# A change to a kernel

A Trainium2 kernel in Tile. Each change is traced through the code before it is run; then its result is given, and at the end why.

## The inputs

From the reference program:

~~~python
kernel_name = 'mk_cond_resid_d1_seqx_r2_c37050'
_drawn_inputs = setup_inputs
def setup_inputs(seed: int=0):
    np.random.seed(seed)
    _w = jnp.asarray
    def _rec_inputs():
        import jax
        import jax.numpy as jnp
        _rk = jax.random.key(seed)
        x = 7.22e-05 + 1 * jax.random.normal(jax.random.fold_in(_rk, 1), (8, 512, 1024), jnp.float32)
        _lenS = 512 - jax.random.randint(jax.random.fold_in(_rk, 7), (8,), 0, max(1, 512 // 4) + 1, jnp.int32)
        _lenS2 = 512 - jax.random.randint(jax.random.fold_in(_rk, 8), (8,), 0, max(1, 512 // 4) + 1, jnp.int32)
        cond_2048 = jax.random.bernoulli(jax.random.fold_in(_rk, 11), 0.5063, (8, 1024)).astype(jnp.float32)
        return (x, cond_2048)
    x, cond_2048 = _rec_inputs()
    def _L0_cond_setup():
        import jax, jax.numpy as jnp
        import numpy as np
        NH = 8
        NEG = -1e+30
        key = jax.random.key(seed)
        k1, k2, k3, k4 = jax.random.split(key, 4)
        B, D, T = (4, 512, 1024)
        x = jax.random.normal(k1, (B, D, T), dtype=jnp.float32)
        mask = jax.random.randint(k2, (B, T), 0, 2).astype(jnp.float32)
        lim = float(np.sqrt(6.0 / (D + D)))
        Wq = jax.random.uniform(k3, (D, D), dtype=jnp.float32, minval=-lim, maxval=lim)
        Wo = jax.random.uniform(k4, (D, D), dtype=jnp.float32, minval=-lim, maxval=lim)
        return {'x': x, 'mask': mask, 'Wq': Wq, 'Wo': Wo}
    _L0_cond_all = _L0_cond_setup()
    _L0_cond_in = {k: v for k, v in _L0_cond_all.items() if k in ('Wq', 'Wo')}
    del _L0_cond_all
    return {'x': x, 'cond_2048': cond_2048, 'L0_cond_Wq': _L0_cond_in['Wq'], 'L0_cond_Wo': _L0_cond_in['Wo']}
def setup_inputs(seed=0):
    import zlib
    import numpy as np
    out = dict(_drawn_inputs(seed))
    spreads = {}
    factors = {}
    for name, (base, spread) in spreads.items():
        noise = np.random.default_rng([zlib.crc32(name.encode()), seed]).standard_normal(out[name].shape)
        drawn = base * np.exp(spread * noise) if base else spread * noise
        out[name] = jnp.asarray(drawn.astype(out[name].dtype))
    for name, factor in factors.items():
        out[name] = (out[name] * factor).astype(out[name].dtype)
    return out
~~~

## The kernel

This version passes the check below. Parts that the changes do not touch are left out, as marked.

~~~python
import math
from collections import deque
from contextlib import ExitStack
import concourse.bass as bass
import concourse.tile as tile
from concourse import mybir
from concourse.masks import make_identity
from concourse._compat import with_exitstack
F32 = mybir.dt.float32
I32 = mybir.dt.int32
AF = mybir.ActivationFunctionType
ALU = mybir.AluOpType
AX = mybir.AxisListType
PSUM = bass.MemoryType.PSUM
DRAM = bass.MemoryType.DRAM
NH = 8
NEG = -1e30
# ... lines 18 to 23 stand in the diff
    B, D, T = x.shape
    P = 128
    DK = D // NH
    SCALE = 1.0 / math.sqrt(DK)
    ND = D // P
    NT = T // P
    NB = 512
    NN = T // NB
    G = NB // P
    A = P // Q
    sb = ctx.enter_context(tc.tile_pool(name="gsb", bufs=2))
    ps = ctx.enter_context(tc.tile_pool(name="gps", bufs=2, space=PSUM))
    dr = ctx.enter_context(tc.tile_pool(name="gdr", bufs=2, space=DRAM))
    def bank(name):
        return ps.tile([P, NB], F32, tag="t", name=name, bufs=4)
    xs, cqs, ncs, npens = {}, {}, {}, {}
    def load_batch(b):
        xs[b] = []
        for c in range(ND):
            xt = sb.tile([P, T], F32, tag="x", name=f"x_{b}_{c}", bufs=ND)
            nc.sync.dma_start(xt, x[b, c * P : (c + 1) * P, :])
            xs[b].append(xt)
    def load_mask(b):
        cq = sb.tile([P, NT], F32, tag="cq", name=f"cq_{b}")
        with nc.allow_non_contiguous_dma(reason="a column of the mask"):
            nc.sync.dma_start(cq, mask[b].rearrange("(t p) -> p t", p=P))
        n = sb.tile([P, NB], F32, tag="nc", name=f"nc_{b}")
        for r in range(2):
            nc.sync.dma_start(
                n[r * DK : (r + 1) * DK, :],
                mask[b, r * NB : (r + 1) * NB].partition_broadcast(DK),
            )
        nc.gpsimd.tensor_scalar(n, n, -SCALE, None, ALU.mult)
        npen = sb.tile([P, T], F32, tag="npen", name=f"npen_{b}")
        nc.sync.dma_start(npen, mask[b].partition_broadcast(P))
        nc.gpsimd.tensor_scalar(npen, npen, -1.0, NEG, ALU.add, ALU.mult)
        cqs[b], ncs[b], npens[b] = cq, n, npen
    q2s, k2s, v4s = {}, {}, {}
    def prep_tasks(b, pr):
        nm = f"{b}_{pr}"
        qT = sb.tile([P, T], F32, tag="qT", name=f"qT_{nm}", bufs=1)
        def project(n):
            cols = slice(n * NB, (n + 1) * NB)
            pq = bank(f"pq_{nm}_{n}")
            for dc in range(ND):
                nc.tensor.matmul(
                    pq,
                    wqT[:, dc, pr * P : (pr + 1) * P],
                    xs[b][dc][:, cols],
                    start=(dc == 0),
                    stop=(dc == ND - 1),
                )
            nc.scalar.copy(qT[:, cols], pq)
            if n < NN - 1:
                return
            for h in range(2):
                rows = slice(h * DK, (h + 1) * DK)
                q2 = sb.tile([P, T], F32, tag="q2", name=f"q2_{nm}_{h}", bufs=3)
                nc.sync.dma_start(q2[0:DK, :], qT[rows, :])
                nc.sync.dma_start(q2[DK:P, 0:NB], qT[rows, NB:T])
                nc.sync.dma_start(q2[DK:P, NB:T], qT[rows, 0:NB])
                k2 = sb.tile([P, NB], F32, tag="k2", name=f"k2_{nm}_{h}", bufs=3)
                nc.gpsimd.tensor_tensor(k2, q2[:, 0:NB], ncs[b], ALU.mult)
                q2s[b, pr, h], k2s[b, pr, h] = q2, k2
        def values():
            v = sb.tile([P, T], F32, tag="v", name=f"v_{nm}", bufs=1)
            nc.vector.transpose(
                v.rearrange("p (j b) -> p b j", j=Q), qT.rearrange("p (b j) -> p b j", j=Q)
            )
            vds[b, pr] = dr.tile([P, T], F32, tag="vd", name=f"vd_{nm}", bufs=3)
            nc.sync.dma_start(vds[b, pr], v)
        return [lambda n=n: project(n) for n in range(NN)] + [values]
    vds = {}
    def spread(b, pr, h):
        if (b, pr) not in vds:
            return
        v4 = sb.tile([P, DK, T // Q], F32, tag="v4", name=f"v4_{b}_{pr}_{h}", bufs=2)
        for a in range(A):
            nc.sync.dma_start(
                v4[a * Q : (a + 1) * Q, :, :].rearrange("i (d j) b -> i d (j b)", d=2),
                vds[b, pr][h * DK : (h + 1) * DK, :].rearrange("(d i) n -> i d n", i=Q),
            )
        v4s[b, pr, h] = v4
    es, rs, sums, ris, tes, rbs, cTs, avs = {}, {}, {}, {}, {}, {}, {}, {}
    def scores(u):
        b, pr, h, c = u
        nm = "%d_%d_%d_%d" % u
        q2, k2 = q2s[b, pr, h], k2s[b, pr, h]
        s = ps.tile([P, T], F32, tag="s", name=f"s_{nm}")
        for r in range(2):
            at = (c * P + r * NB) % T
            nc.tensor.matmul(
                s[:, r * NB : (r + 1) * NB],
                q2[r * DK : (r + 1) * DK, at : at + P],
                k2[r * DK : (r + 1) * DK, :],
                start=True,
                stop=True,
            )
        if c == 0:
            sums[b, pr, h] = sb.tile([P, NT], F32, tag="sum", name=f"sum_{nm}")
            rs[b, pr, h] = sb.tile([P, T // Q, NT, Q], F32, tag="r", name=f"r_{nm}")
        e = sb.tile([P, T], F32, tag="e", name=f"e_{nm}", bufs=3)
        least = sb.tile([P, 1], F32, tag="least", name=f"least_{nm}", bufs=4)
        nc.vector.tensor_tensor_reduce(
            e, s, npens[b], cqs[b][:, c : c + 1], BIG, ALU.add, ALU.min, least
        )
        nc.scalar.activation(
            e, e, AF.Exp, bias=least, scale=-1.0, accum_out=sums[b, pr, h][:, c : c + 1]
        )
        es[u] = e
    def turn(u):
        b, pr, h, c = u
        nc.vector.transpose(
            rs[b, pr, h][:, :, c, :], es.pop(u).rearrange("p (b j) -> p b j", j=Q)
        )
    def invert(head):
        ris[head] = sb.tile([P, NT], F32, tag="ri", name="ri_%d_%d_%d" % head)
        nc.vector.reciprocal(ris[head], sums.pop(head))
    def shares(head):
        b, pr, h = head
        nm = "%d_%d_%d" % head
        ri = ris.pop(head)
        pt = bank(f"pr_{nm}")
# ... lines 147 to 151 left out
        if h == 0:
            rbs[b, pr] = sb.tile([P, T], F32, tag="rb", name=f"rb_{nm}", bufs=1)
# ... lines 154 to 157 left out
    def attend(head, part):
        b, pr, h = head
        nm = "%d_%d_%d" % head
        v4, r = v4s[head], rs[head]
        if part == 0:
            avs[head] = [bank(f"av_{nm}_{a}") for a in range(A)]
        av = avs[head]
# ... lines 165 to 175 left out
        if part == 0:
            return
        rows = slice(h * DK, (h + 1) * DK)
        if h == 0:
            tes[b, pr] = [
                sb.tile([P, NT, A, Q], F32, tag=f"te{m}", name=f"te{m}_{nm}", bufs=1)
                for m in range(2)
            ]
            cTs[b, pr] = [
                sb.tile([P, NB], F32, tag="cT", name=f"cT_{nm}_{n}", bufs=10) for n in range(NN)
            ]
        te = tes[b, pr]
        for a in range(A):
            for m in range(2):
                nc.scalar.copy(
                    te[m][rows, :, a, :],
                    av[a][m * DK : (m + 1) * DK, 0 : NT * Q].rearrange("p (c j) -> p c j", j=Q),
                )
        del avs[head], rs[head]
        flat = [te[m].rearrange("p c a j -> p (c a j)") for m in range(2)]
        for n in range(NN):
            cols = slice(n * NB, (n + 1) * NB)
            nc.gpsimd.tensor_tensor(
                flat[0][rows, cols], flat[0][rows, cols], flat[1][rows, cols], ALU.add
            )
            nc.gpsimd.tensor_tensor(
                cTs[b, pr][n][rows, :], flat[0][rows, cols], rbs[b, pr][rows, cols], ALU.mult
            )
        if h == 1 and pr == ND - 1:
            outs.extend(lambda ec=ec, n=n: output(b, ec, n) for n in range(NN) for ec in range(ND))
    def output(b, ec, n):
        nm = f"{b}_{ec}_{n}"
        cols = slice(n * NB, (n + 1) * NB)
        xr = sb.tile([P, NB], F32, tag="xr", name=f"xr_{nm}")
        nc.sync.dma_start(xr, x[b, ec * P : (ec + 1) * P, cols])
        po = bank(f"po_{nm}")
        for dc in range(ND):
            nc.tensor.matmul(
                po,
                woT[:, dc, ec * P : (ec + 1) * P],
                cTs[b, dc][n],
                start=(dc == 0),
                stop=(dc == ND - 1),
            )
        o = sb.tile([P, NB], F32, tag="o", name=f"o_{nm}")
        nc.scalar.copy(o, po)
        nc.gpsimd.tensor_tensor(o, o, xr, ALU.add)
        nc.gpsimd.dma_start(out[b, ec * P : (ec + 1) * P, cols], o)
    order = [(b, pr) for b in range(B) for pr in range(ND)]
    heads = [(b, pr, h) for b, pr in order for h in range(2)]
    preps, outs = deque(), deque()
    with tc.manual_schedule():
        load_batch(0)
        load_mask(0)
        for task in prep_tasks(*order[0]):
            task()
        for h in range(2):
            spread(*order[0], h)
        last = None
        for i in range(len(heads) + 1):
            head = heads[i] if i < len(heads) else None
            before = heads[i - 1] if i else None
            if head:
                b, pr, h = head
                if h == 0:
                    nxt = order.index((b, pr)) + 1
                    if nxt < len(order):
                        preps.extend(prep_tasks(*order[nxt]))
                elif pr == ND - 2 and b + 1 < B:
                    load_batch(b + 1)
                    load_mask(b + 1)
            for s in range(NT // 2):
                for c in (2 * s, 2 * s + 1):
                    if head:
                        scores((*head, c))
                    if last:
                        turn(last)
                        if last[3] == NT - 1:
                            invert(last[:3])
                    last = (*head, c) if head else None
                if s in (1, 2) and before:
                    attend(before, s - 1)
                    if s == 2 and order.index(before[:2]) + 1 < len(order):
                        spread(*order[order.index(before[:2]) + 1], before[2])
                if s in (0, 3):
                    if preps:
                        preps.popleft()()
                    if outs and not (head and head[2] == 0):
                        outs.popleft()()
                if s == 0 and before:
                    shares(before)
# ... lines 267 to 273 stand in the diff
    DK = D // NH
    SCALE = 1.0 / math.sqrt(DK)
    ND = D // P
    NT = T // P
    NB = 512
    NN = T // NB
# ... lines 280 to 306 stand in the diff
            for d in range(ND):
# ... lines 308 to 325 stand in the diff
            out_offset=bass.IndirectOffsetOnAxis(ap=place[:, b, i : i + 1], axis=0),
            in_=xt,
            in_offset=None,
        )
        if i % G == G - 1:
            for d in range(ND):
# ... lines 332 to 343 stand in the diff
                pt[:, d * n : (d + 1) * n], xin[:n, d * P : (d + 1) * P], ident[:n, :n]
            )
# ... lines 346 to 361 stand in the diff
            nc.tensor.matmul(
                pq[:, :KH],
                wqT[:, d, pr * P : (pr + 1) * P],
                xcs[b][:, d, cols],
                start=(d == 0),
# ... lines 367 to 437 stand in the diff
        for a in range(A):
            nc.sync.dma_start(
                row[:, :, a, :].rearrange("h c j -> (h c) j"), rt[a * Q : a * Q + 2 * NC, :]
            )
        rb = sb.tile([P, W], F32, tag="rb", name=f"rb_{b}_{pr}")
        for h in range(2):
            nc.sync.dma_start(
                rb[h * DK : (h + 1) * DK, :],
# ... lines 446 to 481 stand in the diff
            ods[b] = dr.tile([NK, D], F32, tag="od", name=f"od_{b}")
        po = bank(f"po_{b}_{i}")
        for pr in range(ND):
            nc.tensor.matmul(
                po[:n, :],
                cTs[b, pr][:, i * P : i * P + n],
                woT[:, pr, :],
# ... lines 489 to 580 stand in the diff
    tc: tile.TileContext,
    x: bass.AP,
    mask: bass.AP,
    wq: bass.AP,
    wo: bass.AP,
    out: bass.AP,
):
    nc = tc.nc
    B, D, T = x.shape
    P = 128
    ND = D // P
    NT = T // P
    NB = 512
    const = ctx.enter_context(tc.tile_pool(name="const", bufs=1))
    ident = const.tile([P, P], F32, name="ident")
    make_identity(nc, ident)
    wqT = const.tile([P, ND, D], F32, name="wqT")
    woT = const.tile([P, ND, D], F32, name="woT")
    kept = const.tile([P, B], F32, name="kept")
# ... lines 600 to 605 stand in the diff
        m = sb.tile([P, B, NT], F32, name="m")
        with nc.allow_non_contiguous_dma(reason="the mask by tokens"):
            nc.sync.dma_start(m, mask.rearrange("b (c p) -> p b c", p=P))
        for w, wT, nm in ((wq, wqT, "wq"), (wo, woT, "wo")):
            wn = sb.tile([P, ND, D], F32, name=f"{nm}_n")
            nc.sync.dma_start(wn, w.rearrange("(c p) d -> p c d", p=P))
            for d in range(ND):
                pt = ps.tile([P, NB], F32, tag="t", name=f"{nm}_t{d}")
                for e in range(ND):
                    nc.tensor.transpose(
                        pt[:, e * P : (e + 1) * P], wn[:, e, d * P : (d + 1) * P], ident
                    )
                nc.scalar.copy(wT[:, d, :], pt)
        ones = sb.tile([P, P], F32, name="ones")
        nc.gpsimd.memset(ones, 1.0)
        earlier = sb.tile([P, P], F32, name="earlier")
        nc.gpsimd.affine_select(
            earlier,
            ones,
            pattern=[[1, P]],
            compare_op=ALU.is_gt,
            fill=0.0,
            base=0,
            channel_multiplier=-1,
        )
        token = sb.tile([P, NT], F32, name="token")
        nc.gpsimd.iota(
            token,
            pattern=[[P, NT]],
            base=0,
            channel_multiplier=1,
            allow_small_or_imprecise_dtypes=True,
        )
        cols = m.rearrange("p b c -> p (b c)")
        odd = sb.tile([P, B * NT], F32, name="odd")
        nc.vector.tensor_tensor(odd, cols, cols, ALU.mult)
        nc.vector.tensor_tensor(odd, odd, cols, ALU.not_equal)
        counts = ps.tile([P, 3, B, NT], F32, tag="n", name="counts", bufs=1)
        for i, (left, right) in enumerate(((earlier, cols), (ones, cols), (ones, odd))):
# ... lines 645 to 647 left out
        pos = sb.tile([P, B, NT], F32, name="pos")
        nc.vector.tensor_copy(pos, counts[:, 0, :, :])
        nc.vector.memset(kept, 0.0)
        for c in range(NT):
            nc.vector.tensor_tensor(pos[:, :, c], pos[:, :, c], kept, ALU.add)
            nc.vector.tensor_tensor(kept, kept, counts[:, 1, :, c], ALU.add)
        behind = sb.tile([P, B, NT], F32, name="behind")
        at = sb.tile([P, B, NT], F32, name="at")
        for b in range(B):
            nc.vector.tensor_tensor(behind[:, b, :], token, pos[:, b, :], ALU.subtract)
            nc.vector.tensor_scalar(
                behind[:, b, :], behind[:, b, :], kept[:, b : b + 1], None, ALU.add
            )
        nc.vector.tensor_tensor(at, pos, behind, ALU.subtract)
        nc.vector.tensor_tensor(at, at, m, ALU.mult)
        nc.vector.tensor_tensor(at, at, behind, ALU.add)
        nc.vector.tensor_copy(place, at)
        nc.vector.tensor_scalar(at, pos, float(1 - NK), None, ALU.add)
        nc.vector.tensor_tensor(at, at, m, ALU.mult)
        nc.vector.tensor_scalar(at, at, float(NK - 1), None, ALU.add)
        nc.vector.tensor_copy(origin, at)
        most = sb.tile([P, 2], F32, name="most")
        nc.vector.tensor_reduce(most[:, 0:1], kept, axis=AX.X, op=ALU.max)
        nc.vector.tensor_reduce(
            most[:, 1:2], counts[:, 2, :, :].rearrange("p b c -> p (b c)"), axis=AX.X, op=ALU.add
        )
        nc.vector.tensor_scalar(most[:, 1:2], most[:, 1:2], float(T), None, ALU.mult)
# ... lines 675 to 684 stand in the diff
def kernel(**inputs):
    import numpy as _np
    import concourse.bacc as _bacc
    import concourse.tile as _tile
    from concourse import mybir as _mybir
    from concourse.bass_utils import run_bass_kernel_spmd as _run
    nc = _bacc.Bacc("TRN2", target_bir_lowering=False, num_devices=1)
    arrays, args = {}, []
    for name in _INS:
        a = _np.ascontiguousarray(inputs[name])
        arrays[f"in_{name}_dram"] = a
        args.append(nc.dram_tensor(f"in_{name}_dram", a.shape, _mybir.dt.from_np(a.dtype), kind="ExternalInput").ap())
    for i, (shape, dtype) in enumerate(_OUTS):
        dt = _mybir.dt.from_np(_np.dtype(dtype))
        args.append(nc.dram_tensor(f"out_{i}_dram", shape, dt, kind="ExternalOutput").ap())
    with _tile.TileContext(nc) as tc:
        kernel_body(tc, *args)
    r = _run(nc, [arrays], core_ids=[0])
    got = tuple(r.results[0][f"out_{i}_dram"] for i in range(len(_OUTS)))
    return got[0]
~~~

## The check

Each version is built for the chip and then run in the instruction-level simulator with its race detector on. The run must end, and the outputs must be finite and agree with the reference within bounds. A version can fail by a data race, a semaphore race, a deadlock, NaN or inf, wrong values, a read of memory that it has not written, or a refusal by the build. The simulator fills memory that was never written with NaN and refuses most reads of bytes that still belong to an earlier tile. Tile gives a tile its slot at its first write; tiles of one tag take their slots in the order in which the code first writes them, while other ready work may be reordered; a deadlock over slots is found when the kernel is built.

## Change 1, to the kernel above

~~~diff
--- before.py
+++ after.py
@@ -18,6 +18,7 @@
 BIG = 3.0e38
 Q = 32
 NK = 576
+TINY = 1e-26
 @with_exitstack
 def attention_of_all_tokens(ctx, tc, x, mask, out, ident, wqT, woT):
     nc = tc.nc
@@ -267,7 +268,7 @@
         while outs:
             outs.popleft()()
 @with_exitstack
-def attention_of_kept_tokens(ctx, tc, x, out, ident, wqT, woT, kept, place, origin):
+def attention_of_kept_tokens(ctx, tc, x, out, ident, wqT, woT, kept, place, origin, flag):
     nc = tc.nc
     B, D, T = x.shape
     P = 128
@@ -280,27 +281,46 @@
     G = NB // P
     A = P // Q
     KH = NK // 2
-    KB = NK // Q
     sizes = [min(P, NK - c * P) for c in range(-(-NK // P))]
     NC = len(sizes)
+    LAST = NC - 1
+    assert sizes[LAST] == DK == P // 2
     W = NC * P
     sb = ctx.enter_context(tc.tile_pool(name="fsb", bufs=2))
-    ps = ctx.enter_context(tc.tile_pool(name="fps", bufs=1, space=PSUM))
+    ps = ctx.enter_context(tc.tile_pool(name="fps", bufs=2, space=PSUM))
     dr = ctx.enter_context(tc.tile_pool(name="fdr", bufs=2, space=DRAM))
     keep = ctx.enter_context(tc.tile_pool(name="keep", bufs=1))
     count = keep.tile([P, NK], F32, name="count")
     nc.gpsimd.iota(
         count, pattern=[[1, NK]], base=0, channel_multiplier=0, allow_small_or_imprecise_dtypes=True
     )
+    key = keep.tile([P, NC], F32, name="key")
+    nc.gpsimd.iota(
+        key, pattern=[[P, NC]], base=0, channel_multiplier=1, allow_small_or_imprecise_dtypes=True
+    )
+    nc.vector.tensor_scalar(key[DK:P, LAST:NC], key[DK:P, LAST:NC], float(-DK), None, ALU.add)
+    pads = keep.tile([P, B, NC], F32, name="pads")
+    for b in range(B):
+        nc.vector.tensor_scalar(pads[:, b, :], key, kept[:, b : b + 1], None, ALU.is_ge)
+    pens = keep.tile([P, B, NC], F32, name="pens")
+    nc.vector.tensor_scalar(pens, pads, NEG, None, ALU.mult)
+    halves = keep.tile([P, P], F32, name="halves")
+    for r in range(2):
+        rows = slice(r * DK, (r + 1) * DK)
+        for k in range(2):
+            nc.vector.tensor_copy(halves[rows, k * DK : (k + 1) * DK], ident[rows, rows])
+    nscale = keep.tile([1, P], F32, name="nscale")
+    nc.vector.memset(nscale, -SCALE)
+    low = keep.tile([P, 2, NC], F32, name="low")
+    nc.vector.memset(low, 1.0)
     sums, ris = [], []
     for i in range(2):
         sums.append(keep.tile([P, 2, NC], F32, name=f"sums_{i}"))
         ris.append(keep.tile([P, Q], F32, name=f"ris_{i}"))
-        nc.gpsimd.memset(sums[i], 1.0)
         nc.gpsimd.memset(ris[i], 1.0)
     def bank(name):
-        return ps.tile([P, NB], F32, tag="t", name=name, bufs=4)
-    xs, xbars, xds, xcs, npens = {}, {}, {}, {}, {}
+        return ps.tile([P, NB], F32, tag="t", name=name)
+    xs, xbars, xds, xins, xcs, valids = {}, {}, {}, {}, {}, {}
     def load_batch(b):
         xs[b] = {}
         for r in range(NN):
@@ -308,18 +328,23 @@
                 t = sb.tile([P, NB], F32, tag="x", name=f"x_{b}_{d}_{r}", bufs=NN * ND)
                 nc.sync.dma_start(t, x[b, d * P : (d + 1) * P, r * NB : (r + 1) * NB])
                 xs[b][d, r] = t
-        xbars[b] = sb.tile([P, ND, NN], F32, tag="xbar", name=f"xbar_{b}")
-        npens[b] = sb.tile([P, NK], F32, tag="npen", name=f"npen_{b}")
-        nc.gpsimd.tensor_scalar(
-            npens[b], count, kept[:, b : b + 1], NEG / SCALE, ALU.is_ge, ALU.mult
-        )
-        xds[b] = dr.tile([T, D], F32, tag="xd", name=f"xd_{b}")
+    def queries_of(b):
+        valid = sb.tile([P, NK], F32, tag="valid", name=f"valid_{b}")
+        nc.gpsimd.tensor_scalar(valid, count, kept[:, b : b + 1], None, ALU.is_lt)
+        part = sb.tile([P, KH], F32, tag="part", name=f"part_{b}")
+        for r in range(2):
+            rows = slice(r * DK, (r + 1) * DK)
+            nc.gpsimd.tensor_copy(part[rows, :], valid[rows, r * KH : (r + 1) * KH])
+        valids[b] = valid, part
     def sort(b, i):
         r, at = divmod(i * P, NB)
         pt = bank(f"xt_{b}_{i}")
         for d in range(ND):
             nc.tensor.transpose(pt[:, d * P : (d + 1) * P], xs[b][d, r][:, at : at + P], ident)
-        xt = sb.tile([P, D], F32, tag="xt", name=f"xt_{b}_{i}")
+        if i == 0:
+            xds[b] = dr.tile([T, D], F32, tag="xd", name=f"xd_{b}")
+            xbars[b] = sb.tile([P, ND, NN], F32, tag="xbar", name=f"xbar_{b}")
+        xt = sb.tile([P, D], F32, tag="xt", name=f"xt_{b}_{i}", bufs=4)
         nc.scalar.copy(xt, pt)
         nc.gpsimd.indirect_dma_start(
             out=xds[b],
@@ -332,12 +357,17 @@
                 nc.vector.tensor_reduce(
                     xbars[b][:, d, r : r + 1], xs[b][d, r], axis=AX.X, op=ALU.add
                 )
+    def load_rows(b):
+        xins[b] = []
+        for i, n in enumerate(sizes):
+            xin = sb.tile([P, D], F32, tag="xin", name=f"xin_{b}_{i}", bufs=NC)
+            nc.sync.dma_start(xin[:n, :], xds[b][i * P : i * P + n, :])
+            xins[b].append(xin)
     def collect(b, i):
         n = sizes[i]
         if i == 0:
-            xcs[b] = sb.tile([P, ND, NK], F32, tag="xc", name=f"xc_{b}")
-        xin = sb.tile([P, D], F32, tag="xin", name=f"xin_{b}_{i}", bufs=3)
-        nc.sync.dma_start(xin[:n, :], xds[b][i * P : i * P + n, :])
+            xcs[b] = sb.tile([P, ND, NK], F32, tag="xc", name=f"xc_{b}", bufs=1)
+        xin = xins[b][i]
         pt = bank(f"xc_{b}_{i}")
         for d in range(ND):
             nc.tensor.transpose(
@@ -346,16 +376,17 @@
         nc.scalar.copy(
             xcs[b][:, :, i * P : i * P + n], pt[:, : ND * n].rearrange("p (d n) -> p d n", d=ND)
         )
-        if i == NC - 1:
+        if i == LAST:
             mean = sb.tile([P, ND], F32, tag="mean", name=f"mean_{b}")
             nc.vector.tensor_tensor(mean, xbars[b][:, :, 0], xbars[b][:, :, 1], ALU.add)
             nc.vector.tensor_scalar(xcs[b][:, :, NK - 1], mean, 1.0 / T, None, ALU.mult)
-    qTs, v4s = {}, {}
-    def project(b, pr, hf):
+    qTs, vs, tops, biases = {}, {}, {}, {}
+    def project(pair, hf):
+        b, pr = pair
         nm = f"{b}_{pr}"
         if hf == 0:
-            qTs[b, pr] = sb.tile([P, NK], F32, tag="qT", name=f"qT_{nm}", bufs=3)
-        qT = qTs[b, pr]
+            qTs[pair] = sb.tile([P, W], F32, tag="qT", name=f"qT_{nm}", bufs=4)
+        qT = qTs[pair]
         cols = slice(hf * KH, (hf + 1) * KH)
         pq = bank(f"pq_{nm}_{hf}")
         for d in range(ND):
@@ -367,71 +398,123 @@
                 stop=(d == ND - 1),
             )
         nc.scalar.copy(qT[:, cols], pq[:, :KH])
-        if hf == 0:
-            return
-        v = sb.tile([P, NK], F32, tag="v", name=f"v_{nm}", bufs=1)
-        nc.vector.transpose(
-            v.rearrange("p (j k) -> p k j", j=Q), qT.rearrange("p (k j) -> p k j", j=Q)
-        )
-        vd = dr.tile([P, NK], F32, tag="vd", name=f"vd_{nm}")
-        nc.sync.dma_start(vd, v)
-        v4 = sb.tile([P, 2, DK, KB], F32, tag="v4", name=f"v4_{nm}")
-        for a in range(A):
-            nc.sync.dma_start(
-                v4[a * Q : (a + 1) * Q, :, :, :].rearrange("i h (g j) k -> i (h g) (j k)", j=Q),
-                vd.rearrange("(g i) n -> i g n", i=Q),
-            )
-        v4s[b, pr] = v4
-    es, rs, rbs, cTs = {}, {}, {}, {}
+        if hf == 1:
+            nc.gpsimd.tensor_copy(qT[:, NK:W], qT[:, NK - DK : NK])
+    def values(pair):
+        nm = "%d_%d" % pair
+        qT = qTs[pair]
+        v = sb.tile([P, NC, P], F32, tag="v", name=f"v_{nm}", bufs=4)
+        for at, n in ((0, LAST), (LAST, 1)):
+            pt = bank(f"v_{nm}_{at}")
+            for i in range(n):
+                c = at + i
+                nc.tensor.transpose(
+                    pt[:, i * P : (i + 1) * P], qT[:, c * P : (c + 1) * P], ident
+                )
+            nc.vector.tensor_copy(
+                v[:, at : at + n, :], pt[:, : n * P].rearrange("p (c d) -> p c d", d=P)
+            )
+        vs[pair] = v
+        sq = sb.tile([P, NC, P], F32, tag="sq", name=f"sq_{nm}", bufs=1)
+        nc.gpsimd.tensor_tensor(sq, v, v, ALU.mult)
+        lengths = sb.tile([P, 2 * NC], F32, tag="len", name=f"len_{nm}")
+        nc.vector.tensor_reduce(
+            lengths,
+            sq.rearrange("p c (h d) -> p (c h) d", h=2),
+            axis=AX.X,
+            op=ALU.add,
+        )
+        tops[pair] = sb.tile([P, 1], F32, tag="top", name=f"top_{nm}")
+        nc.vector.tensor_reduce(tops[pair], lengths, axis=AX.X, op=ALU.max)
+    def longest(pair):
+        nm = "%d_%d" % pair
+        pt = bank(f"top_{nm}")
+        nc.tensor.transpose(pt[:1, :P], tops[pair], ident)
+        tops[pair] = sb.tile([1, 1], F32, tag="top1", name=f"top1_{nm}")
+        nc.vector.tensor_reduce(tops[pair], pt[:1, :P], axis=AX.X, op=ALU.max)
+    def bias_of(pair):
+        b, pr = pair
+        pt = bank(f"bias_{b}_{pr}")
+        nc.tensor.matmul(pt[:, 0:1], nscale, tops.pop(pair), start=True, stop=True)
+        m = sb.tile([P, 1], F32, tag="m", name=f"m_{b}_{pr}")
+        nc.vector.tensor_copy(m, pt[:, 0:1])
+        biases[pair] = sb.tile([P, NC], F32, tag="bias", name=f"bias_{b}_{pr}")
+        nc.vector.tensor_scalar(biases[pair], pens[:, b, :], m, None, ALU.add)
+    es, avs, rbs, cTs = {}, {}, {}, {}
     def scores(pair, c):
+        qT, nm = qTs[pair], "%d_%d_%d" % (*pair, c)
+        heads = [slice(h * DK, (h + 1) * DK) for h in range(2)]
+        keys = slice(c * P, c * P + sizes[c])
+        if c < LAST:
+            e = sb.tile([P, 2, 2, KH], F32, tag="e", name=f"e_{nm}", bufs=6)
+        else:
+            e = sb.tile([P, 1, 2, KH], F32, tag="el", name=f"el_{nm}")
+            s = ps.tile([P, 2, NB], F32, tag="s", name=f"s_{nm}")
+        for hf in range(2):
+            queries = slice(hf * KH, (hf + 1) * KH)
+            to = slice(0, P)
+            if c < LAST:
+                s = ps.tile([P, 2, NB], F32, tag="s", name=f"s_{nm}_{hf}")
+            else:
+                to = slice(hf * DK, (hf + 1) * DK)
+            for h in range(2):
+                nc.tensor.matmul(
+                    s[to, h, :KH], qT[heads[h], keys], qT[heads[h], queries], start=True, stop=True
+                )
+            if c < LAST or hf == 1:
+                nc.scalar.activation(
+                    e[:, hf if c < LAST else 0, :, :],
+                    s[:, :, :KH],
+                    AF.Exp,
+                    bias=biases[pair][:, c : c + 1],
+                    scale=SCALE,
+                )
+        es[pair, c] = e
+    def add_up(pair, c):
         b, pr = pair
-        qT, n = qTs[pair], sizes[c]
-        nm = f"{b}_{pr}_{c}"
-        s = [ps.tile([P, 2, NB], F32, tag=f"s{h}", name=f"s{h}_{nm}") for h in range(2)]
-        for hf in range(2):
-            for h in range(2):
-                rows = slice(h * DK, (h + 1) * DK)
-                nc.tensor.matmul(
-                    s[h][:n, hf, :KH],
-                    qT[rows, c * P : c * P + n],
-                    qT[rows, hf * KH : (hf + 1) * KH],
-                    start=True,
-                    stop=True,
-                )
-        if c == 0:
-            rs[pair] = sb.tile([P, 2, KB, NC, Q], F32, tag="r", name=f"r_{nm}")
-        acc = sums[pr % 2]
+        valid, part = valids[b]
+        e = es[pair, c]
         for h in range(2):
-            e = sb.tile([P, NK], F32, tag="e", name=f"e{h}_{nm}", bufs=5)
-            least = sb.tile([P, 1], F32, tag="least", name=f"least{h}_{nm}", bufs=6)
+            junk = sb.tile([P, NK], F32, tag="junk", name=f"junk_{b}_{pr}_{c}_{h}", bufs=1)
+            n = NK if c < LAST else KH
             nc.vector.tensor_tensor_reduce(
-                e[:n, :].rearrange("p (f k) -> p f k", f=2),
-                s[h][:n, :, :KH],
-                npens[b][:n, :].rearrange("p (f k) -> p f k", f=2),
-                -SCALE,
-                BIG,
+                junk[:, :n].rearrange("p (f k) -> p f k", k=KH),
+                e[:, :, h, :],
+                (valid if c < LAST else part).rearrange("p (f k) -> p f k", k=KH),
+                1.0,
+                0.0,
+                ALU.mult,
                 ALU.add,
-                ALU.min,
-                least[:n, :],
-            )
-            nc.scalar.activation(
-                e[:n, :],
-                e[:n, :],
-                AF.Exp,
-                bias=least[:n, :],
-                scale=-1.0,
-                accum_out=acc[:n, h, c : c + 1],
-            )
-            es[pair, c, h] = e
-    def turn(pair, c, h):
-        n = sizes[c]
-        nc.vector.transpose(
-            rs[pair][:n, h, :, c, :], es.pop((pair, c, h))[:n, :].rearrange("p (k j) -> p k j", j=Q)
-        )
+                sums[pr % 2][:, h, c : c + 1],
+            )
+    def attend(pair):
+        nm = "%d_%d" % pair
+        v = vs.pop(pair)
+        av = ps.tile([P, 2, NB], F32, tag="av", name=f"av_{nm}", bufs=1)
+        for c in range(NC):
+            e = es[pair, c]
+            for hf in range(2):
+                for h in range(2):
+                    head = slice(h * DK, (h + 1) * DK)
+                    keys = slice(0, P) if c < LAST else slice(hf * DK, (hf + 1) * DK)
+                    nc.tensor.matmul(
+                        av[head, hf, :KH],
+                        v[keys, c, head],
+                        e[keys, hf if c < LAST else 0, h, :],
+                        start=(c == 0),
+                        stop=(c == LAST),
+                    )
+        avs[pair] = av
     def invert(pair):
         b, pr = pair
-        ri = ris[pr % 2]
-        nc.vector.reciprocal(ri[:, : 2 * NC], sums[pr % 2].rearrange("p h c -> p (h c)"))
+        acc, ri = sums[pr % 2], ris[pr % 2]
+        pt = bank(f"half_{b}_{pr}")
+        nc.tensor.matmul(pt[:, 0:2], halves, acc[:, :, LAST], start=True, stop=True)
+        nc.vector.tensor_copy(acc[:, :, LAST], pt[:, 0:2])
+        for h in range(2):
+            nc.vector.tensor_tensor(acc[:, h, :], acc[:, h, :], pads[:, b, :], ALU.add)
+        nc.vector.tensor_tensor(low, low, acc, ALU.min)
+        nc.vector.reciprocal(ri[:, : 2 * NC], acc.rearrange("p h c -> p (h c)"))
         rt = sb.tile([P, Q], F32, tag="rt", name=f"rt_{b}_{pr}")
         nc.vector.transpose(rt, ri)
         row = dr.tile([2, NC, A, Q], F32, tag="row", name=f"row_{b}_{pr}")
@@ -446,36 +529,19 @@
                 row[h].rearrange("c a j -> (c a j)").partition_broadcast(DK),
             )
         rbs[pair] = rb
-    def attend(pair):
-        b, pr = pair
-        v4, r = v4s.pop(pair), rs.pop(pair)
-        av = [bank(f"av_{b}_{pr}_{a}") for a in range(A)]
-        chunks = [sum(n > a * Q for n in sizes) for a in range(A)]
-        for k in range(KB):
-            for h in range(2):
-                for a in range(A):
-                    quad = slice(a * Q, (a + 1) * Q)
-                    nc.tensor.matmul(
-                        av[a][h * DK : (h + 1) * DK, : chunks[a] * Q],
-                        v4[quad, h, :, k],
-                        r[quad, h, k, : chunks[a], :].rearrange("p c j -> p (c j)"),
-                        start=(k == 0),
-                        stop=(k == KB - 1),
-                    )
-        cT = sb.tile([P, W], F32, tag="cT", name=f"cT_{b}_{pr}", bufs=ND + 3)
-        rb4 = rbs.pop(pair).rearrange("p (c a j) -> p c a j", a=A, j=Q)
-        cT4 = cT.rearrange("p (c a j) -> p c a j", a=A, j=Q)
-        for a in range(A):
-            m = chunks[a]
-            nc.vector.tensor_tensor(
-                cT4[:, :m, a, :],
-                av[a][:, : m * Q].rearrange("p (c j) -> p c j", j=Q),
-                rb4[:, :m, a, :],
-                ALU.mult,
-            )
+    def contexts(pair):
+        cT = sb.tile([P, NK], F32, tag="cT", name="cT_%d_%d" % pair, bufs=ND + 3)
+        av, rb = avs.pop(pair), rbs.pop(pair)
+        nc.vector.tensor_tensor(
+            cT.rearrange("p (f k) -> p f k", f=2),
+            av[:, :, :KH],
+            rb[:, :NK].rearrange("p (f k) -> p f k", f=2),
+            ALU.mult,
+        )
         nc.vector.tensor_copy(cT[:, NK - 1 : NK], qTs.pop(pair)[:, NK - 1 : NK])
         cTs[pair] = cT
-    ods, gs = {}, {}
+    ods, gs, xrs = {}, {}, {}
+    stores = [[], []]
     def output(b, i):
         n = sizes[i]
         if i == 0:
@@ -489,92 +555,151 @@
                 start=(pr == 0),
                 stop=(pr == ND - 1),
             )
-        oc = sb.tile([P, D], F32, tag="oc", name=f"oc_{b}_{i}")
+        oc = sb.tile([P, D], F32, tag="oc", name=f"oc_{b}_{i}", bufs=4)
         nc.scalar.copy(oc[:n, :], po[:n, :])
-        nc.sync.dma_start(ods[b][i * P : i * P + n, :], oc[:n, :])
-        if i == NC - 1:
-            gs[b] = {}
-    def fetch(b, i):
-        g = sb.tile([P, D], F32, tag="g", name=f"g_{b}_{i}", bufs=6)
-        nc.gpsimd.indirect_dma_start(
-            out=g,
-            out_offset=None,
-            in_=ods[b],
-            in_offset=bass.IndirectOffsetOnAxis(ap=origin[:, b, i : i + 1], axis=0),
-        )
-        gs[b][i] = g
+        stores[0].append(
+            lambda: nc.sync.dma_start(ods[b][i * P : i * P + n, :], oc[:n, :])
+        )
+    def load_rest(b):
+        for r in range(NN):
+            for d in range(ND):
+                xr = sb.tile([P, NB], F32, tag="xr", name=f"xr_{b}_{r}_{d}", bufs=NN * ND)
+                nc.sync.dma_start(xr, x[b, d * P : (d + 1) * P, r * NB : (r + 1) * NB])
+                xrs[b, r, d] = xr
+    def fetch(b):
+        for i in range(NT):
+            g = sb.tile([P, D], F32, tag="g", name=f"g_{b}_{i}", bufs=NT)
+            nc.gpsimd.indirect_dma_start(
+                out=g,
+                out_offset=None,
+                in_=ods[b],
+                in_offset=bass.IndirectOffsetOnAxis(ap=origin[:, b, i : i + 1], axis=0),
+            )
+            gs[b, i] = g
     def finish(b, r, d):
-        if d == 0:
-            for i in range(r * G, (r + 1) * G):
-                fetch(b, i)
-        xr = sb.tile([P, NB], F32, tag="xr", name=f"xr_{b}_{r}_{d}", bufs=3)
-        cols = slice(r * NB, (r + 1) * NB)
-        nc.sync.dma_start(xr, x[b, d * P : (d + 1) * P, cols])
+        xr = xrs.pop((b, r, d))
         pt = bank(f"o_{b}_{r}_{d}")
         for i in range(G):
             nc.tensor.transpose(
-                pt[:, i * P : (i + 1) * P], gs[b][r * G + i][:, d * P : (d + 1) * P], ident
+                pt[:, i * P : (i + 1) * P], gs[b, r * G + i][:, d * P : (d + 1) * P], ident
             )
         nc.vector.tensor_tensor(xr, pt, xr, ALU.add)
-        nc.sync.dma_start(out[b, d * P : (d + 1) * P, cols], xr)
+        stores[0].append(
+            lambda: nc.sync.dma_start(out[b, d * P : (d + 1) * P, r * NB : (r + 1) * NB], xr)
+        )
+    def issue_stores():
+        for store in stores[1]:
+            store()
+        stores[1] = stores[0]
+        stores[0] = []
     pairs = [(b, pr) for b in range(B) for pr in range(ND)]
-    def tasks_of(b, pr):
-        todo = []
-        if pr < ND - 1:
-            todo += [(1.9, lambda hf=hf: project(b, pr + 1, hf)) for hf in range(2)]
-        elif b + 1 < B:
-            todo += [(1.9, lambda hf=hf: project(b + 1, 0, hf)) for hf in range(2)]
-        if pr < 2 and b + 1 < B:
-            half = range(pr * NT // 2, (pr + 1) * NT // 2)
-            todo += [(0.5, lambda i=i: sort(b + 1, i)) for i in half]
-        if b > 0 and pr < 3:
-            mine = {0: (0, 1), 1: (2, 3), 2: (4,)}[pr]
-            todo += [(3.4, lambda i=i: output(b - 1, i)) for i in mine]
-        if pr == 2 and b + 1 < B:
-            todo += [(0.5, lambda i=i: collect(b + 1, i)) for i in range(NC)]
-        if pr == ND - 1 and b > 0:
-            todo += [(0.5, lambda r=r, d=d: finish(b - 1, r, d)) for r in range(NN) for d in range(ND)]
+    def tasks_of(p):
+        b, pr = pairs[p]
+        front, back, end = [], [], []
+        if p + 2 < len(pairs):
+            ahead = pairs[p + 2]
+            front = [(2.0, lambda hf=hf: project(ahead, hf)) for hf in range(2)]
+            front.append((0.6, lambda: values(ahead)))
+        if b + 1 < B:
+            if pr < 2:
+                mine = range(0, 5) if pr == 0 else range(5, NT)
+                back += [(0.5, lambda i=i: sort(b + 1, i)) for i in mine]
+            if pr == 2:
+                front = [(0.5, lambda i=i: collect(b + 1, i)) for i in range(NC)] + front
+        if b > 0:
+            if pr < 3:
+                mine = {0: (0, 1), 1: (2, 3), 2: (4,)}[pr]
+                (back if pr else end).extend((3.6, lambda i=i: output(b - 1, i)) for i in mine)
+            else:
+                back += [(0.5, lambda r=r, d=d: finish(b - 1, r, d)) for r in range(NN) for d in range(ND)]
+        return mix(front, back) + end
+    def mix(front, back):
+        todo, t = [], [0.0, 0.0]
+        lists = [deque(front), deque(back)]
+        total = [max(0.1, sum(c for c, _ in x)) for x in lists]
+        while lists[0] or lists[1]:
+            k = 0 if lists[0] and (not lists[1] or t[0] / total[0] <= t[1] / total[1]) else 1
+            cost, task = lists[k].popleft()
+            t[k] += cost
+            todo.append((cost, task))
         return todo
     with tc.manual_schedule():
         load_batch(0)
+        queries_of(0)
         for i in range(NT):
             sort(0, i)
+        load_rows(0)
+        load_batch(1)
         for i in range(NC):
             collect(0, i)
-        for hf in range(2):
-            project(0, 0, hf)
-        waiting = []
-        for p in range(len(pairs) + 1):
-            pair = pairs[p] if p < len(pairs) else None
+        for pair in pairs[:2]:
+            for hf in range(2):
+                project(pair, hf)
+            values(pair)
+            longest(pair)
+            bias_of(pair)
+        for p, pair in enumerate(pairs):
+            b, pr = pair
             before = pairs[p - 1] if p else None
-            todo = []
-            if pair:
-                if pair[1] == 0 and pair[0] + 1 < B:
-                    load_batch(pair[0] + 1)
-                todo = tasks_of(*pair)
-            share = sum(t for t, _ in todo) / (NC - 1)
+            todo = tasks_of(p)
+            share = sum(t for t, _ in todo) / NC
             done = 0.0
             for c in range(NC):
-                if pair:
-                    scores(pair, c)
-                for late in waiting:
-                    turn(*late)
-                waiting = [(pair, c, h) for h in range(2)] if pair else []
-                if before and c == 0:
+                scores(pair, c)
+                if c:
+                    add_up(pair, c - 1)
+                if c == 0 and before:
+                    add_up(before, LAST)
                     invert(before)
-                if before and c == 1:
-                    attend(before)
-                if c != 1:
-                    limit = share * (c if c else 1)
-                    while todo and (done < limit - 0.3 or c == NC - 1):
-                        cost, task = todo.pop(0)
-                        task()
-                        done += cost
+                if c == 2 and before:
+                    contexts(before)
+                if 0 < p < len(pairs) - 1:
+                    if c == 0:
+                        longest(pairs[p + 1])
+                    if c == 1:
+                        bias_of(pairs[p + 1])
+                if pr == 0 and c == 1 and b + 1 < B:
+                    queries_of(b + 1)
+                if pr == 2 and c == 0 and b + 1 < B:
+                    load_rows(b + 1)
+                    if b + 2 < B:
+                        load_batch(b + 2)
+                if pr == 2 and c == 3 and b > 0:
+                    load_rest(b - 1)
+                if pr == 3 and c == 0 and b > 0:
+                    fetch(b - 1)
+                while todo and (done < share * (c + 1) - 0.3 or c == LAST):
+                    cost, task = todo.pop(0)
+                    task()
+                    done += cost
+                issue_stores()
+            attend(pair)
+        last = pairs[-1]
+        add_up(last, LAST)
+        invert(last)
+        issue_stores()
+        load_rest(B - 1)
+        worst = sb.tile([P, 1], F32, tag="worst", name="worst")
+        nc.vector.tensor_reduce(worst, low.rearrange("p h c -> p (h c)"), axis=AX.X, op=ALU.min)
+        pt = bank("worst_t")
+        nc.tensor.transpose(pt[:1, :P], worst, ident)
+        one = sb.tile([1, 1], F32, tag="one", name="one")
+        nc.vector.tensor_reduce(one, pt[:1, :P], axis=AX.X, op=ALU.min)
+        nc.vector.tensor_scalar(one, one, TINY, None, ALU.is_lt)
+        nc.vector.tensor_copy(flag, one)
+        contexts(last)
         for i in range(NC):
             output(B - 1, i)
+            issue_stores()
+        issue_stores()
+        issue_stores()
+        fetch(B - 1)
         for r in range(NN):
             for d in range(ND):
                 finish(B - 1, r, d)
+                issue_stores()
+        issue_stores()
+        issue_stores()
 @with_exitstack
 def kernel_body(
     ctx: ExitStack,
@@ -600,6 +725,7 @@
     place = const.tile([P, B, NT], I32, name="place")
     origin = const.tile([P, B, NT], I32, name="origin")
     verdict = const.tile([P, 1], I32, name="verdict")
+    flag = const.tile([1, 1], I32, name="flag")
     with tc.tile_pool(name="start", bufs=1) as sb, tc.tile_pool(
         name="pstart", bufs=2, space=PSUM
     ) as ps:
@@ -675,10 +801,12 @@
         nc.vector.tensor_tensor(most[:, 0:1], most[:, 0:1], most[:, 1:2], ALU.add)
         nc.vector.tensor_scalar(most[:, 0:1], most[:, 0:1], float(2 * T), None, ALU.min)
         nc.vector.tensor_copy(verdict, most[:, 0:1])
+    nc.vector.memset(flag, 1)
     choice = nc.values_load(verdict[0:1, 0:1], min_val=0, max_val=2 * T)
-    with tc.If(choice < NK) as few:
-        attention_of_kept_tokens(tc, x, out, ident, wqT, woT, kept, place, origin)
-    with few.Else():
+    with tc.If(choice < NK):
+        attention_of_kept_tokens(tc, x, out, ident, wqT, woT, kept, place, origin, flag)
+    again = nc.values_load(flag[0:1, 0:1], min_val=0, max_val=1)
+    with tc.If(again > 0):
         attention_of_all_tokens(tc, x, mask, out, ident, wqT, woT)
 _INS = ['x', 'cond_2048', 'L0_cond_Wq', 'L0_cond_Wo']
 _OUTS = [((8, 512, 1024), 'float32')]
~~~

### Trace

1. Hunks in order.
   - `TINY` is added, and the kept function gains `flag`.
   - The constants change: `KB` goes, `LAST`=4 comes, PSUM default bufs becomes 2, and `key`, `pads`, `pens`, `halves`, `nscale`, `low` are new. The `sums` memset goes.
   - `npens` becomes `valids`. `xds` and `xbars` tiles move into `sort`. `load_rows` takes over the loads of `collect`, and `xc` has one slot.
   - `qT` widens to W=640. `values`, `longest`, `bias_of` are new.
   - `scores`, `add_up`, `attend`, `invert`, `contexts` are rewritten with PSUM tags `s` and `av`.
   - `output` and `finish` defer stores through `stores`. `load_rest` and `fetch` are hoisted.
   - The task lists, main loop and tail are rewritten.
   - If/Else becomes two Ifs, the second on `flag`.

2. Space. PSUM: `t` 2 banks, `s` 2×2, `av` 1×2, total 8 of 8. SBUF in bytes: x 16384, valid+part 6912, xt 8192, xin 10240, xc 9216, qT 10240, v 10240, sq 2560, e 27648, el 4608, junk 2304, rb 5120, cT 16128, oc 8192, g 16384, xr 16384, about 171 KB. `keep` adds about 4.3 KB, constants about 17.5 KB, small tiles about 1 KB. About 194,000 against roughly 212,992 leaves ample room.

3. New constants. `key[p,c]`=128c+p, and rows 64..127 of column 4 lose 64, giving 448+p, so 512..575. `pads` is 1 where key ≥ kept. `halves[p,m]`=1 when p≡m mod 64, from `ident[rows, rows]` written to both column halves. Every byte is written before use.

4. `scores`. For c<4, per hf, `s[:, h, :288]` lies in bank h, from row tile h. PSUM notes in the Trainium skill forbid two row tiles in one bank at once; here row tile h always goes to bank h. For c=4 the output partitions are hf·64, still bank h, so both hf share a bank only from one row tile, in other quadrants. `start=True` clears only `has_written` bits, not data, and hf=1 writes other partitions, so hf=0 survives. One activation then reads all 128 partitions, all written.

5. `attend`. Does the last chunk pair keys and queries correctly? `el[hf*64+k, 0, h, q]` is key 512+k, query 288·hf+q. `v[hf*64.., 4, head]` must hold keys 512..575 in both halves: `qT[:, NK:W]` is copied from `qT[:, 512:576]`, and the transpose of columns 512:640 gives that. Group (head, hf) starts at c=0 in its own quadrants of bank hf. At c=4 row tile hf writes only bank hf. The preceding K=128 matmuls into bank 1 are in another tiling mode (128 rows against 64) than the c=4 ones from row tile 64, so they do not conflict even where the partitions are the same. No collision remains.

6. Sums without the memset. `add_up` writes `[:, h, c]` on 128 partitions for c=0..4, h=0,1, so nothing stale is read. `junk[:, :n]` views are [128,2,288] or [128,1,288], matching `e[:, :, h, :]`. `part` carries valid queries of half hf in partition half hf, as `el` does. The scale 1.0, start value 0.0, mult then add give the masked sum. Scores are symmetric, since q serves as key, so the sum by key is the denominator by query. `halves` then adds the two partial sums of chunk 4, and `pads` makes zero rows 1 before `reciprocal`.

7. Bias. `longest` transposes [128,1] to [1,128] and reduces; `bias_of` multiplies by -SCALE with K=1. By Cauchy the exponent is at most 0. Padded keys get about -1e30, where exp gives 0. With q variance near 1 and 64 dims, squared lengths run from perhaps 25 to 130, so a query's own term is at least about exp(-13), far above 1e-26. `flag` becomes 0.

8. Slots of `qT` (4): project(p+2) during p needs qT(p-2), last read in contexts(p-2) at p-1, c=2. Free. `v` (4): attend releases earlier. `e` (6): four of p plus two of p+1; c=2 of p+1 needs e(p,0), read by attend(p), issued already. `bias`, `top`, `m` (2): longest(p+1) precedes values(p+2) at c=0. `av` (1): contexts(p-1) at c=2 precedes attend(p). `valid` (2): add_up of (b-1,3) chunk 4 comes at c=0 and `queries_of(b + 1)` at c=1.

9. Does `output(b-1, 0)` in pr=0 run before `contexts` of (b-1,3) at c=2? For a middle batch front 4.6, back 2.5, end 7.2: share 2.86, limits 2.56, 5.42, 8.28. The outputs begin once 7.1 is done, so at c=2, after `contexts(before)`. For b=7: total 11.8, share 2.36; c=0 reaches 4.0, c=1 limit 4.42 takes it to 4.6 and stops; the output comes at c=2. Each name exists.

10. Does `fetch(b-1)` at pr=3, c=0 come before the deferred store of output 4? That would read unwritten rows 512..575. In pr=2, `mix` gives collect 0 (0.5), then 0.07 ≤ 0 is false, so output 4 is second; the c=0 limit is 1.84, so both run at c=0. The store is issued at the end of c=1. For b=7, front is empty, share 0.72, limit 0.42, so c=0 again. pr=1 stores are out by the end of pr=2's c=0. Closed by two `issue_stores` calls before pr=3.

11. Deferred stores and slots. `oc` (4) holds at most the outputs of two adjacent trips, never above 4. `xr` (8): load_rest(b-1) at pr=2, c=3 needs stores of finish(b-2), issued by c=0 of the next batch. At the tail, c=4 of pair 31 moves the rest to `stores[1]`; the `issue_stores()` before `load_rest(B - 1)` issues them. The final fetch follows two further calls. Lambdas capture each call's own locals.

12. Inputs. `load_rows(b + 1)` at pr=2, c=0 follows sorts finished by pr=1; collects follow in that trip's tasks. `xc` single slot: projections of (b,3) end in pr=1. `load_batch(b + 2)` refills x after all its sorts. `cT` (7): four of b-1 plus (b,0), (b,1), (b,2); output 4 frees in pr=2.

13. `contexts`: PSUM `av` and SBUF `rb`, only one PSUM operand; columns of rb index 128c+32a+j, the query number. Column 575 receives the mean's value; kept ≤ 575, so no key is lost.

14. Control flow. `flag` is set to 1, then 0 inside the first If; `values_load(flag...)` follows it, and Tile orders tracked tiles. Kept counts near 518±16 stay under 576. The second body is skipped, so `out` is written once. Whether the builder takes a second runtime If on a loaded value is like the first.

15. Weighing. No fault was found. The riskiest new access is the `ods` gather in `fetch`, closed by output 4 falling at c=0 of pr=2. A residual doubt is some builder check on the two Ifs or on narrow fp32 matmuls. The forecast is that it passes.

Verdict before the run: it passes the check (chance of passing: 83 in 100).

### Result

The version passed the check.

## Why change 1 passed

A near version deadlocked:

~~~text
DeadlockException: Deadlock detected!
Tile xr_7_1_2_7106 (needed by I-7107, InstDMACopy from kernel.py::567) is waiting for a slot of tag 'xr' of pool 'fsb' (bufs=8); all of that tag's slots are held by xr_6_1_2_6868, xr_6_1_3_6870, xr_7_0_0_7094, xr_7_0_1_7096, xr_7_0_2_7098, xr_7_0_3_7100, xr_7_1_0_7102, xr_7_1_1_7104.
If the tiles on a line above must be live at the same time, raise bufs= for their tag or give some of them another tag.
  line 827, in kernel: with _tile.TileContext(nc) as tc:
~~~

From that version to this one:

~~~diff
--- before.py
+++ after.py
@@ -676,7 +676,8 @@
             attend(pair)
         last = pairs[-1]
-        load_rest(B - 1)
         add_up(last, LAST)
         invert(last)
+        issue_stores()
+        load_rest(B - 1)
         worst = sb.tile([P, 1], F32, tag="worst", name="worst")
         nc.vector.tensor_reduce(worst, low.rearrange("p h c -> p (h c)"), axis=AX.X, op=ALU.min)
~~~

The easiest place to break is the deferred stores at the tail. The `xr` tag has `bufs=NN * ND`, which is 8, and `load_rest(B - 1)` writes eight tiles. A slot frees only when the store that `finish` put in `stores[0]` is issued, and `issue_stores` holds each store back by one call.

In the last pair only eight `finish` tasks of cost 0.5 remain, so `share` is 0.8. Trips 0 to 3 run six of them, and `c == LAST` runs the last two, r=1 with d=2 and d=3. The `issue_stores()` of that trip only moves their stores to `stores[1]`.

The version that passed calls `issue_stores()` before `load_rest(B - 1)`, so all eight slots can free. The near version placed `load_rest(B - 1)` ahead of any further call. Its message shows `xr_6_1_2_6868` and `xr_6_1_3_6870` still holding slots. Six loads fitted, and `xr_7_1_2_7106` waited for a store written later in the manual schedule. Slot count and store order come from the code; the slot deadlock comes from the message. Tile found it while building, so no program of the near version reached a chip.

For middle batches, stores left from `pr` 3 go out at the first `issue_stores()` of the next batch, before `load_rest(b - 1)` at `pr == 2 and c == 3`.

The trace in hindsight. The forecast was right, and step 11 decided it: it says the `issue_stores()` before `load_rest(B - 1)` issues the rest, which the near version's deadlock confirms. Step 15 ranked the `ods` gather as the riskiest access; that gather was sound too, as step 10's limits 1.84 and 0.42 recount correctly. Step 14 left the second runtime `tc.If` to likeness with the first, a guess, and step 15 kept a doubt about narrow fp32 matmuls; the result settles both for the builder and the simulator. Whether the fallback body ran was not shown, and chip behaviour was not run.

To carry over. When stores are deferred through a queue of pending calls in a manual schedule, run the last trips by hand and check that each next load of that tag, as written, finds a slot not held by an unissued store.
